# Vision transformer tower with final norm, sparse attention and lookup feed-forward

A Trainium2 kernel in raw Bass, and a series of changes to it. Each change is traced through the code, then its result is given.

`build_tower` runs `DEPTH` layers over groups of `G = 4` images. The tensor engine follows the list `plan`, while the scalar, vector and GpSimd engines run their own unrolled bodies in matching order. Scores go through `PAIR[0]`, transposed scores through `PAIR[1]`, the front products and the transposed maxima through the two `FR` banks, and the other products of a group through the two `WK` banks, where `fplace` and `place` give each use a bank and a number. Most hand-overs use a `Count` semaphore: `upto` waits for completions of a given pass, and for a PSUM bank a matching `taken` count gives the buffer back. `build_norm`, `build_attention` and `build_ffn` follow with the same scheme; the last one weighs `act_in` unit by unit before it accumulates the output in `OT`.

## The inputs

The reference program's inputs, by name, type and shape:

~~~text
x: float32 [64, 3, 224, 224]
cls_tok: float32 [1, 1, 128]
L0_tok_conv_w: float32 [768, 128]
L0_tok_conv_b: float32 [128]
L0_tok_cls_token: float32 [1, 1, 128]
L0_tok_pos_embed: float32 [1, 197, 128]
L0_tok_ln1_w: float32 [4, 128]
L0_tok_ln1_b: float32 [4, 128]
L0_tok_qkv_w: float32 [4, 128, 384]
L0_tok_qkv_b: float32 [4, 384]
L0_tok_proj_w: float32 [4, 128, 128]
L0_tok_proj_b: float32 [4, 128]
L0_tok_ln2_w: float32 [4, 128]
L0_tok_ln2_b: float32 [4, 128]
L0_tok_fc1_w: float32 [4, 128, 256]
L0_tok_fc1_b: float32 [4, 256]
L0_tok_fc2_w: float32 [4, 256, 128]
L0_tok_fc2_b: float32 [4, 128]
L0_tok_norm_w: float32 [128]
L0_tok_norm_b: float32 [128]
L0_attn_Wq: float32 [128, 128]
L0_attn_Wk: float32 [128, 128]
L0_attn_Wv: float32 [128, 128]
L0_attn_Wo: float32 [128, 128]
L0_attn_pW1: float32 [64, 1]
L0_attn_pb1: float32 [64]
L0_attn_pW2: float32 [1, 64]
L0_attn_pb2: float32 [1]
L0_ffn_Wq: float32 [128, 1024]
L0_ffn_bq: float32 [1024]
L0_ffn_keys: float32 [8, 2, 64, 64]
L0_ffn_w_down: float32 [4096, 128]
L0_ffn_w_up: float32 [4096, 128]
~~~

## The kernel

This version passes the check below. Parts that the changes do not touch are left out, as marked.

~~~python
from contextlib import ExitStack
import concourse.bass as bass
from concourse import mybir
ALU = mybir.AluOpType
ACT = mybir.ActivationFunctionType
AX = mybir.AxisListType
F32 = mybir.dt.float32
DIM = 128
HEADS = 8
HD = DIM // HEADS
HID = 256
PATCHES = 196
TOK = PATCHES + 1
C = 99
W = 2 * C
KC = 3 * 16 * 16 // 128
G = 4
EPS = 1e-5
PARTS = 3
QPARTS, KPARTS = (0, 0, 0, 1, 1, 2), (0, 1, 2, 0, 1, 0)
STACK = len(QPARTS) * HD
QW, KW, VW, PW, F1W, F2W = 0, 128, 256, 384, 640, 896
VB, PB, F2B = 1152, 1280, 1408
LN1W, LN1B, LN2W, LN2B, QB, KB, F1B = 1536, 1537, 1538, 1539, 1540, 1541, 1542
NW = 1544
class Count:
    made = []
    def __init__(self, sem, per):
        self.sem, self.per = sem, per
        Count.made.append(self)
    def after(self, it, k):
        return it * self.per + (k + 1)
def start(nc):
# ... lines 34 to 39 left out
def build_tower(nc, ctx, B, DEPTH, x_in, base_in, convw_in, layer_in, h, ident):
    NG = B // G
    sb = lambda name, shape: ctx.enter_context(nc.sbuf_tensor(name, shape, F32))
    sem = lambda name: ctx.enter_context(nc.semaphore(name))
    XB = 3
    with ExitStack() as c2:
        xbuf = c2.enter_context(nc.sbuf_tensor("xbuf", [128, XB, KC, W], F32))
        convw = c2.enter_context(nc.sbuf_tensor("convw", [128, KC, DIM], F32))
        base = c2.enter_context(nc.sbuf_tensor("base", [C, 2, 2, DIM], F32))
        emb = [c2.enter_context(nc.psum_tensor(f"emb{i}", [C, 2, DIM], F32)) for i in range(2)]
# ... lines 50 to 84 left out
    NPAIR = 2
    with ExitStack() as c2:
        sb = lambda name, shape, dt=F32: c2.enter_context(nc.sbuf_tensor(name, shape, dt))
# ... lines 88 to 102 left out
        mparts = sb("mparts", [C, G, 2, PARTS, HEADS], BF16)
        mrows = sb("mrows", [PARTS * HEADS, G, W], BF16)
        probs = sb("probs", [C, 4, 2, 2, W])
        oraw = sb("oraw", [128, 2, 2, W])
        rsum = sb("rsum", [C, 2, 2, 4])
        o = sb("o", [C, G, 2, DIM])
        oT = sb("oT", [128, G, W])
        gT = sb("gT", [128, G // 2, 2, 2, W])
        PAIR = [c2.enter_context(nc.psum_tensor(f"PAIR{i}", [C, 2, 512], F32)) for i in range(NPAIR)]
        FR = [c2.enter_context(nc.psum_tensor(f"FR{i}", [128, 512], F32)) for i in range(2)]
        WK = [c2.enter_context(nc.psum_tensor(f"WK{i}", [128, 512], F32)) for i in range(2)]
        EARLY = 2
        FRONT_AT = {(2, 2): 0, (3, 0): 1, (3, 3): 2}
        plan = []
        late = [("S", j, p) for j in range(EARLY, G) for p in range(4)]
        for i in range(G + 1):
            for p in range(4):
                plan += [late.pop(0)] if late else []
                if i < G:
                    plan.append(("ST", i, p))
                if p == 0 and i >= 1:
                    plan.append(("av", i - 1, 1))
                if p == 1 and i in (1, 2):
                    plan.append(("max", EARLY + i - 1))
                if p == 2 and i < G:
                    plan.append(("av", i, 0))
                if p == 3 and i >= 1:
                    plan.append(("turn", i - 1))
                if (i, p) in FRONT_AT:
                    plan.append(("front", FRONT_AT[i, p]))
        after = [("next S", j, p) for j in range(EARLY) for p in range(4)]
        for a in range(G // 2):
            plan += [("oT", a), ("proj", a)]
        plan += [after.pop(0), after.pop(0)]
        for a in range(G // 2):
            for piece in (("ln2", a), ("f1", a, 0), ("f1", a, 1)):
                plan += [piece, after.pop(0)]
        plan += [("next max", 0), ("f2", 0), ("f2", 1), ("next max", 1)]
        assert EARLY == 2 and G == 4
        SEAT = {"S": 0, "ST": 1}
        uses = [u for u in plan if u[0] not in ("S", "ST", "front", "max", "next S", "next max") and not (u[0] == "av" and u[2] == 1)]
        assert len(uses) % 2 == 0
        place = {u: (n % 2, n // 2) for n, u in enumerate(uses)}
        fuses = [("ln1", a) for a in range(G // 2)] + [(name, a) for a in range(G // 2) for name in ("q", "k", "v")]
        fuses += [("max", j) for j in range(G)]
        fplace = {u: (n % 2, n // 2) for n, u in enumerate(fuses)}
        work_ready = [Count(sem(f"work_ready{b}"), len(uses) // 2) for b in range(2)]
        work_taken = [Count(sem(f"work_taken{b}"), len(uses) // 2) for b in range(2)]
        front_ready = [Count(sem(f"front_ready{b}"), len(fuses) // 2) for b in range(2)]
        front_taken = [Count(sem(f"front_taken{b}"), len(fuses) // 2) for b in range(2)]
        wts_loaded = sem("wts_loaded")
        filled = sem("filled")
# ... lines 155 to 173 left out
        block = c2.enter_context(nc.Block())
        def steps(eng, front, rest_of_front=None):
            with eng.Fori(0, DEPTH) as layer:
                eng.wait_ge(wts_loaded, layer * 16 + 16)
                eng.sem_inc(spare, 1)
                front(layer * (NG + 1), 0, 0)
                with eng.Fori(0, NG // 2) as pair:
                    for par in range(2):
                        g = pair * 2 + par
                        yield layer * NG + g, layer * (NG + 1) + g, g * G, (g + 1) % NG * G, par
                if rest_of_front:
                    rest_of_front(layer * (NG + 1) + NG, 0)
        def upto(eng, count, it, k):
            eng.wait_ge(count.sem, count.after(it, k))
        def ready(eng, it, *use):
            b, n = place[use]
            upto(eng, work_ready[b], it, n + 1)
            return WK[b]
        def taken(eng, it, *use):
            b, n = place[use]
            upto(eng, work_taken[b], it, n + 1)
# ... lines 195 to 209 left out
        def is_fready(*use):
            return front_ready[fplace[use][0]].sem
        def is_ftaken(*use):
            return front_taken[fplace[use][0]].sem
        def is_ready(*use):
            return work_ready[place[use][0]].sem
        def is_taken(*use):
            return work_taken[place[use][0]].sem
# ... lines 218 to 264 left out
        def _(pe):
# ... lines 266 to 272 left out
            def rows(ps, a, src, col, done):
# ... lines 274 to 278 left out
                mm.then_inc(done, 1)
            def front(f, piece):
                if piece == 0:
                    for a in range(G // 2):
                        turn_norm(ffree(pe, f, "ln1", a), f, 0, a, is_fready("ln1", a))
                    return
                a = piece - 1
                assert fplace["q", a][0] == fplace["ln1", a][0]
                for name, col in (("q", QW), ("k", KW)):
                    nc.tensor.matmul(ffree(pe, f, name, a)[:, 0:2 * W], wts[:, col:col + 128], yT[:, 0, 2 * a:2 * a + 2, :],
                                     start=True, stop=True).then_inc(is_fready(name, a), 1)
                rows(ffree(pe, f, "v", a), a, yT[:, 0], VW, is_fready("v", a))
# ... lines 291 to 308 left out
            def attend(it, f, par, j, half):
# ... lines 310 to 315 left out
                for kc in range(2):
                    keys = C if kc == 0 else TOK - C
                    for g in range(4):
                        hd = 4 * half + g
                        mm = nc.tensor.matmul(ps[32 * g:32 * g + 32, half * W:half * W + W], vaug[0:keys, par, j, kc, hd, :],
                                              probs[0:keys, hd // 2, hd % 2, kc, :], start=(kc == 0), stop=(kc == 1),
                                              skip_group_check=True)
                mm.then_inc(av_half.sem if half == 0 else is_ready("av", j, 0), 1)
            def turn(it, j):
                ps = free(pe, it, "turn", j)
# ... lines 326 to 331 left out
            def turn_max(f, j):
                ps = ffree(pe, f, "max", j)
                upto(pe, msplit, f, 5 * j + 5)
                for qc in range(2):
                    mm = nc.tensor.transpose(ps[:].bitcast(BF16)[0:PARTS * HEADS, qc * 100:qc * 100 + C],
                                             mparts[:, j, qc].rearrange("p n h -> p (n h)"), identb[0:C, 0:C])
                mm.then_inc(is_fready("max", j), 1)
            def layer_front(f, img, par):
                for piece in range(3):
                    front(f, piece)
                maxima(f, par, range(EARLY))
            def maxima(f, par, images):
                for j in images:
                    for p in range(4):
                        scores(f, par, j, p)
                    turn_max(f, j)
            for it, f, img, next_img, par in steps(pe, layer_front, lambda f, par: maxima(f, par, range(EARLY, G))):
                for step in plan:
# ... lines 350 to 366 left out
                    elif what == "oT":
                        ps = free(pe, it, "oT", a)
                        for j in (2 * a, 2 * a + 1):
                            taken(pe, it, "turn", j)
                            for c in range(2):
                                mm = nc.tensor.transpose(ps[:, (j % 2) * W + c * C:(j % 2) * W + c * C + C], o[:, j, c, :], ident[0:C, 0:C])
                        mm.then_inc(is_ready("oT", a), 1)
                    elif what == "proj":
                        taken(pe, it, "oT", a)
# ... lines 376 to 378 left out
                    elif what == "f1":
# ... lines 380 to 382 left out
                        nc.tensor.matmul(ps[:, 0:2 * W], wts[:, F1W + 128 * hh:F1W + 128 * hh + 128],
                                         yT[:, 1, 2 * a:2 * a + 2, :], start=True, stop=True).then_inc(is_ready("f1", a, hh), 1)
                    elif what == "f2":
                        ps = free(pe, it, "f2", a)
# ... lines 387 to 397 left out
        def _(act):
            A = nc.scalar
            def front(f, piece):
                if piece == 0:
                    for a in range(G // 2):
                        ps = fready(act, f, "ln1", a)
                        A.activation(flat(yT[:, 0, 2 * a:2 * a + 2, :]), ps[:, 0:2 * W], ACT.Identity,
                                     scale=wts[:, LN1W:LN1W + 1], bias=wts[:, LN1B:LN1B + 1]).then_inc(is_ftaken("ln1", a), 1)
                    return
                a = piece - 1
                for s in stacked:
                    upto(act, s, f, 0)
                for t, (name, b) in enumerate((("q", QB), ("k", KB))):
                    ps = fready(act, f, name, a)
                    A.activation(flat(parts[:, t, 0, 2 * a:2 * a + 2, :]), ps[:, 0:2 * W], ACT.Identity,
                                 bias=wts[:, b:b + 1]).then_inc(high_done.sem, 1)
            def copy_max(f, j):
                ps = fready(act, f, "max", j)
                upto(act, max_stacked[j], f, 0)
                A.copy(mrows[:, j].rearrange("p (q w) -> p q w", q=2),
                       ps[:].bitcast(BF16)[0:PARTS * HEADS, 0:200].rearrange("p (q w) -> p q w", q=2)[:, :, 0:C]
                       ).then_inc(is_ftaken("max", j), 1)
            def layer_front(f, img, par):
                for piece in range(3):
                    front(f, piece)
                for j in range(EARLY):
                    copy_max(f, j)
            def rest_of_front(f, par):
                for j in range(EARLY, G):
                    copy_max(f, j)
            for it, f, img, next_img, par in steps(act, layer_front, rest_of_front):
                for i in range(G + 1):
                    for p in range(4):
                        if i < G:
                            ps = seat_ready(act, it, "ST", i, p)
                            if i >= 1 and p == 0:
                                upto(act, av_half, it, i)
                            if i >= 1 and p == 2:
                                ready(act, it, "av", i - 1, 0)
                            A.activation(probs[:, p].rearrange("p h k w -> p h (k w)"), ps[:, :, 0:2 * W], ACT.Exp,
                                         scale=float(HD) ** -0.5).then_inc(pair_taken[SEAT["ST"]].sem, 1)
                        if p == 0 and i >= 1:
                            ps = ready(act, it, "av", i - 1, 0)
                            if i >= 3:
                                ready(act, it, "turn", i - 3)
                            A.copy(oraw[:, (i - 1) % 2].rearrange("p h w -> p (h w)"), ps[:, 0:2 * W]
                                   ).then_inc(is_taken("av", i - 1, 0), 1)
                        if p == 1 and i in (1, 2):
                            copy_max(f, EARLY + i - 1)
                        if (i, p) in FRONT_AT:
                            front(f + 1, FRONT_AT[i, p])
                for a in range(G // 2):
                    ps = ready(act, it, "oT", a)
                    A.copy(flat(oT[:, 2 * a:2 * a + 2, :]), ps[:, 0:2 * W]).then_inc(is_taken("oT", a), 1)
                for a in range(G // 2):
                    ps = ready(act, it, "ln2", a)
                    A.activation(flat(yT[:, 1, 2 * a:2 * a + 2, :]), ps[:, 0:2 * W], ACT.Identity,
                                 scale=wts[:, LN2W:LN2W + 1], bias=wts[:, LN2B:LN2B + 1]).then_inc(is_taken("ln2", a), 1)
                    for hh in range(2):
                        ps = ready(act, it, "f1", a, hh)
                        A.activation(flat(gT[:, a, hh]), ps[:, 0:2 * W], ACT.Gelu,
                                     bias=wts[:, F1B + hh:F1B + hh + 1]).then_inc(is_taken("f1", a, hh), 1)
                for j in range(EARLY):
                    copy_max(f + 1, j)
        @block.vector
        def _(dve):
            V = nc.vector
# ... lines 465 to 468 left out
            def statistics(it, img, n):
                for j in range(G):
                    for c in range(2):
                        V.bn_stats(stats[:, n, j, c, :], h[:, img + j, c, :]).then_inc(stats_done[n].sem, 1)
                upto(dve, stats_done[n], it, 2 * G)
                dve.sem_inc(spare, 1)
                for j in range(G):
                    for c in range(2):
                        agg = V.bn_aggr(mv[:, n, j, c, :], stats[:, n, j, c, :])
                agg.then_inc(mv_done[n].sem, 1)
            def normalise(it, img, n):
                upto(dve, rstd_done[n], it, 1)
                for j in range(G):
                    for c in range(2):
                        zz = V.tensor_scalar(z[:, n, j, c, :], h[:, img + j, c, :], mv[:, n, j, c, 0:1],
                                             rstd[:, n, j, c:c + 1], ALU.subtract, ALU.mult)
                    zz.then_inc(z_done[n].sem, 1)
            def front(f, par, a):
                pair = slice(2 * a, 2 * a + 2)
                for t, (name, b) in enumerate((("q", QB), ("k", KB))):
                    n = 2 * a + t
                    upto(dve, high_done, f, n + 1)
                    ps = FR[fplace[(name, a)][0]]
                    part = lambda i: flat(parts[:, t, i, pair, :])
                    rs = flat(rest[:, t])
                    V.scalar_tensor_tensor(rs, ps[:, 0:2 * W], wts[:, b:b + 1], part(0), ALU.add, ALU.subtract
                                           ).then_inc(is_ftaken(name, a), 1)
                    ftaken(dve, f, name, a)
                    V.tensor_copy(part(1), rs).then_inc(mid_done.sem, 1)
                    upto(dve, mid_done, f, n + 1)
                    V.tensor_tensor(part(2), rs, part(1), ALU.subtract).then_inc(low_done.sem, 1)
                    upto(dve, low_done, f, n + 1)
                ps = fready(dve, f, "v", a)
                for jj in range(2):
                    vv = V.tensor_tensor(
                        vaug[:, par, 2 * a + jj, :, :, 0:HD],
                        ps[0:C, jj * 256:jj * 256 + 256].rearrange("p (n h e) -> p n h e", n=2, h=HEADS),
                        wts[0:C, VB:VB + 128].rearrange("p (n h e) -> p n h e", n=1, h=HEADS).to_broadcast([C, 2, HEADS, HD]),
                        ALU.add)
                vv.then_inc(is_ftaken("v", a), 1)
            def layer_front(f, img, par):
# ... lines 510 to 513 left out
                for j in range(EARLY):
                    maxima(f, j)
            def maxima(f, j, pairs=range(4)):
                for p in pairs:
                    ps = seat_ready(dve, f, "S", j, p)
                    V.tensor_reduce(negmax[:, j, :, 2 * p:2 * p + 2].rearrange("p q h -> p h q"),
                                    ps[:, :, 0:2 * W].rearrange("p h (q k) -> p h q k", q=2)[:, :, :, 0:TOK],
                                    axis=AX.X, op=ALU.max, negate=True).then_inc(pair_taken[SEAT["S"]].sem, 1)
            def rest_of_front(f, par):
                for j in range(EARLY, G):
                    maxima(f, j)
            def add_to_h(it, img, name, n, a):
                if a == 0:
                    upto(dve, bias_added[n], it, 1)
                ps = ready(dve, it, name, a)
                hp = h[:, bass.ds(img + 2 * a, 2), :, :].rearrange("p i c d -> p (i c d)")
                V.tensor_tensor(hp, hp, ps[0:C, :], ALU.add).then_inc(is_taken(name, a), 1)
            for it, f, img, next_img, par in steps(dve, layer_front, rest_of_front):
                dve.sem_inc(spare, 1)
                for j in range(EARLY, G):
                    maxima(f, j)
                statistics(f + 1, next_img, 0)
                for i in range(G):
                    if i >= 1:
                        taken(dve, it, "turn", i - 1)
                    ps = ready(dve, it, "turn", i)
                    pv = ps[0:C, :].rearrange("p (n e) -> p n e", e=32)
                    V.reciprocal(rsum[:].rearrange("p q h g -> p (q h g)"), pv[:, :, HD]).then_inc(rsum_done.sem, 1)
                    upto(dve, rsum_done, it, i + 1)
                    V.tensor_tensor(o[:, i].rearrange("p q (h e) -> p (q h) e", e=HD), pv[:, :, 0:HD],
                                    rsum[:].rearrange("p q h (g o) -> p (q h g) o", o=1).to_broadcast([C, 2 * HEADS, HD]),
                                    ALU.mult).then_inc(is_taken("turn", i), 1)
                    if i == 0:
                        normalise(f + 1, next_img, 0)
                    if i in (1, 2):
                        front(f + 1, 1 - par, i - 1)
                for a in range(G // 2):
                    add_to_h(it, img, "proj", 0, a)
                taken(dve, it, "proj", G // 2 - 1)
                dve.sem_inc(spare, 1)
                statistics(it, img, 1)
                maxima(f + 1, 0, [0, 1])
                normalise(it, img, 1)
                maxima(f + 1, 0, [2, 3])
                maxima(f + 1, 1)
                for a in range(G // 2):
                    add_to_h(it, img, "f2", 1, a)
                taken(dve, it, "f2", G // 2 - 1)
                dve.sem_inc(spare, 1)
        @block.gpsimd
        def _(pool):
            P = nc.gpsimd
            P.memset(neghalf[:], -0.5).then_inc(filled, 1)
            P.memset(rstd[:], 0.0).then_inc(filled, 1)
            pool.wait_ge(filled, 6)
            def deviations(it, n):
                upto(pool, mv_done[n], it, 1)
                pool.sem_inc(spare, 1)
                P.tensor_scalar(rstd[:, n], mv[:, n, :, :, 1], EPS, None, ALU.add).then_inc(veps_done[n].sem, 1)
                upto(pool, veps_done[n], it, 1)
                P.tensor_tensor(rstd[:, n], rstd[:, n], neghalf[:], ALU.pow).then_inc(rstd_done[n].sem, 1)
            def add_bias(img, n, col):
                pool.sem_inc(spare, 1)
                hp = h[:, bass.ds(img, G), :, :].rearrange("p i c d -> p (i c) d")
                P.tensor_tensor(hp, hp, wts[0:C, col:col + 128].rearrange("p (n d) -> p n d", n=1)
                                .to_broadcast([C, 2 * G, DIM]), ALU.add).then_inc(bias_added[n].sem, 1)
            def split_max(f, j):
                seat_taken(pool, f, "S", j, 3)
                pool.sem_inc(spare, 1)
                m = negmax[:, j]
                for n, op in enumerate((lambda: P.tensor_copy(mparts[:, j, :, 0], m),
                                        lambda: P.tensor_tensor(mrest[:, 0], m, mparts[:, j, :, 0], ALU.subtract),
                                        lambda: P.tensor_copy(mparts[:, j, :, 1], mrest[:, 0]),
                                        lambda: P.tensor_tensor(mrest[:, 1], mrest[:, 0], mparts[:, j, :, 1], ALU.subtract),
                                        lambda: P.tensor_copy(mparts[:, j, :, 2], mrest[:, 1]))):
                    op().then_inc(msplit.sem, 1)
                    upto(pool, msplit, f, 5 * j + n + 1)
                    pool.sem_inc(spare, 1)
            def layer_front(f, img, par):
                deviations(f, 0)
                for j in range(EARLY):
                    split_max(f, j)
            def rest_of_front(f, par):
                for j in range(EARLY, G):
                    split_max(f, j)
            for it, f, img, next_img, par in steps(pool, layer_front, rest_of_front):
                upto(pool, z_done[0], f, G)
                add_bias(img, 0, PB)
                rest_of_front(f, par)
                deviations(f + 1, 0)
                deviations(it, 1)
                split_max(f + 1, 0)
                upto(pool, z_done[1], it, G)
                add_bias(img, 1, F2B)
                split_max(f + 1, 1)
def build_norm(nc, B, normw_in, cls_in, h):
    with ExitStack() as ctx:
        sb = lambda name, shape: ctx.enter_context(nc.sbuf_tensor(name, shape, F32))
        sem = lambda name: ctx.enter_context(nc.semaphore(name))
        wb = sb("norm_wb", [C, 2, DIM])
        stats = sb("n_stats", [C, G, 2, 6])
        mv = sb("n_mv", [C, G, 2, 2])
        rstd = sb("n_rstd", [C, G, 2])
# ... lines 617 to 629 left out
        def _(sp):
            sp.dma_start(wb[:], normw_in).then_inc(loaded, 16)
            sp.wait_ge(shifted.sem, shifted.after(B // G, 0))
            sp.dma_start(h[C - 1:C, :, 1, :], cls_in).then_inc(cls_stored, 16)
            sp.wait_ge(cls_stored, 16)
        @block.vector
        def _(dve):
            dve.wait_ge(loaded, 16)
            with dve.Fori(0, B // G) as it:
                for j in range(G):
                    for c in range(2):
                        nc.vector.bn_stats(stats[:, j, c, :], h[:, it * G + j, c, :]).then_inc(stats_done.sem, 1)
                dve.wait_ge(stats_done.sem, stats_done.after(it, 2 * G))
                dve.sem_inc(spare, 1)
                for j in range(G):
                    for c in range(2):
                        agg = nc.vector.bn_aggr(mv[:, j, c, :], stats[:, j, c, :])
                agg.then_inc(mv_done.sem, 1)
                dve.wait_ge(rstd_done.sem, rstd_done.after(it, 1))
                for j in range(G):
                    for c in range(2):
                        zz = nc.vector.tensor_scalar(z[:, 0, j, c, :], h[:, it * G + j, c, :], mv[:, j, c, 0:1],
                                                     rstd[:, j, c:c + 1], ALU.subtract, ALU.mult)
                zz.then_inc(z_done.sem, 1)
                dve.wait_ge(z_done.sem, z_done.after(it, 1))
                row = lambda n: wb[:, n:n + 1, :].to_broadcast([C, 2 * G, DIM])
                nc.vector.tensor_tensor(z[:, 1].rearrange("p j c d -> p (j c) d"), z[:, 0].rearrange("p j c d -> p (j c) d"),
                                        row(0), ALU.mult).then_inc(scaled.sem, 1)
                dve.wait_ge(scaled.sem, scaled.after(it, 1))
                nc.vector.tensor_tensor(h[:, bass.ds(it * G, G), :, :].rearrange("p j c d -> p (j c) d"),
                                        z[:, 1].rearrange("p j c d -> p (j c) d"), row(1), ALU.add).then_inc(shifted.sem, 1)
        @block.gpsimd
        def _(pool):
            nc.gpsimd.memset(neghalf[:], -0.5).then_inc(filled, 1)
            pool.wait_ge(filled, 1)
            with pool.Fori(0, B // G) as it:
                pool.wait_ge(mv_done.sem, mv_done.after(it, 1))
                pool.sem_inc(spare, 1)
                nc.gpsimd.tensor_scalar(rstd[:], mv[:, :, :, 1], EPS, None, ALU.add).then_inc(veps_done.sem, 1)
                pool.wait_ge(veps_done.sem, veps_done.after(it, 1))
                nc.gpsimd.tensor_tensor(rstd[:], rstd[:], neghalf[:], ALU.pow).then_inc(rstd_done.sem, 1)
AQ, AK, AV, AO = 0, 128, 256, 384
AMASK = 640
ANW = 648
TOPK = W // 10
SEG = 2 * HEADS
def build_attention(nc, B, attw_in, h, ident):
    with ExitStack() as ctx:
        sb = lambda name, shape: ctx.enter_context(nc.sbuf_tensor(name, shape, F32))
        sem = lambda name: ctx.enter_context(nc.semaphore(name))
# ... lines 680 to 697 left out
        SC = [ctx.enter_context(nc.psum_tensor(f"a_SC{i}", [C, 512], F32)) for i in range(2)]
        WT = [ctx.enter_context(nc.psum_tensor(f"a_WT{i}", [C, 512], F32)) for i in range(2)]
        OT = ctx.enter_context(nc.psum_tensor("a_OT", [128, 512], F32))
        PR = ctx.enter_context(nc.psum_tensor("a_PR", [C, 512], F32))
        ZK = ctx.enter_context(nc.psum_tensor("a_ZK", [128, 512], F32))
        QV = ctx.enter_context(nc.psum_tensor("a_QV", [128, 512], F32))
# ... lines 704 to 735 left out
        def upto(eng, count, n, k):
            eng.wait_ge(count.sem, count.after(n, k))
        @block.sync
        def _(sp):
            sp.dma_start(wts[:], attw_in).then_inc(loaded, 16)
        @block.tensor
        def _(pe):
            def front(n):
                upto(pe, z_done, n, 1)
                upto(pe, k_taken, n, 0)
                for c in range(2):
                    mm = nc.tensor.transpose(z_ps[:, c * C:c * C + C], z[:, c, :], ident[0:C, 0:C])
                mm.then_inc(z_turned.sem, 1)
                upto(pe, zT_done, n, 1)
                upto(pe, v_taken, n, 0)
                nc.tensor.matmul(q_ps, wts[:, AQ:AQ + 128], zT[:], start=True, stop=True).then_inc(q_ready.sem, 1)
                nc.tensor.matmul(k_ps, wts[:, AK:AK + 128], zT[:], start=True, stop=True).then_inc(k_ready.sem, 1)
                upto(pe, q_taken, n, 1)
                upto(pe, k_taken, n, 1)
                for hd in range(HEADS):
                    if hd >= 2:
                        upto(pe, mag_done, n, hd - 1)
                    for c in range(2):
                        mm = nc.tensor.matmul(SC[hd % 2][:, c * W:c * W + W], qm[:, hd, c * C:c * C + C], kT[:],
                                              start=True, stop=True)
                    mm.then_inc(scores_ready.sem, 1)
# ... lines 762 to 810 left out
        def _(act):
            def front(n, par):
                upto(act, z_turned, n, 1)
                upto(act, v_ready, n, 0)
                nc.scalar.copy(zT[:], z_ps).then_inc(zT_done.sem, 1)
                upto(act, q_ready, n, 1)
                for hd in range(HEADS):
                    cp = nc.scalar.activation(qm[:, hd], q_ps, ACT.Identity, scale=wts[:, AMASK + hd:AMASK + hd + 1])
                cp.then_inc(q_taken.sem, 1)
                upto(act, k_ready, n, 1)
                nc.scalar.copy(kT[:], k_ps).then_inc(k_taken.sem, 1)
# ... lines 822 to 832 left out
            def back(n):
# ... lines 834 to 840 left out
                act.sem_inc(spare, 1)
                nc.scalar.copy(oT[:].rearrange("p k w -> p (k w)"), OT[:, 0:2 * W]).then_inc(oT_taken.sem, 1)
            act.wait_ge(loaded, 16)
            act.wait_ge(filled, 2)
# ... lines 845 to 858 left out
        def _(dve):
            V = nc.vector
            def statistics(n, img):
                for c in range(2):
                    V.bn_stats(stats[:, c, :], h[:, img, c, :]).then_inc(stats_done.sem, 1)
                upto(dve, stats_done, n, 2)
                dve.sem_inc(spare, 1)
                for c in range(2):
                    agg = V.bn_aggr(mv[:, c, :], stats[:, c, :])
                agg.then_inc(mv_done.sem, 1)
            def normalise(n, img):
                upto(dve, rstd_done, n, 1)
                upto(dve, z_turned, n, 0)
                dve.sem_inc(spare, 1)
                for c in range(2):
                    zz = V.tensor_scalar(z[:, c, :], h[:, img, c, :], mv[:, c, 0:1], rstd[:, c:c + 1], ALU.subtract, ALU.mult)
                zz.then_inc(z_done.sem, 1)
# ... lines 876 to 890 left out
            def coefficients(n, par):
# ... lines 892 to 900 left out
                )):
                    step().then_inc(coef_done.sem, 1)
                    upto(dve, coef_done, n, k + 1)
            def pick(n, par, next_img, first=False):
                upto(dve, mag_done, n, HEADS)
                dve.sem_inc(spare, 1)
# ... lines 907 to 935 left out
        def _(pool):
            def deviations(n):
                upto(pool, mv_done, n, 1)
                pool.sem_inc(spare, 1)
                nc.gpsimd.tensor_scalar(rstd[:], mv[:, :, 1], EPS, None, ALU.add).then_inc(veps_done.sem, 1)
                upto(pool, veps_done, n, 1)
                nc.gpsimd.tensor_tensor(rstd[:], rstd[:], neghalf[:], ALU.pow).then_inc(rstd_done.sem, 1)
            def weigh(n, par):
                upto(pool, coef_done, n, 7)
                pool.sem_inc(spare, 1)
                nc.gpsimd.tensor_tensor(wgt[:], mag[:, par], left[:, par], ALU.subtract).then_inc(kept.sem, 1)
                upto(pool, kept, n, 1)
                nc.gpsimd.tensor_tensor(wgt[:], wgt[:], small[:, 5:6, :].rearrange("p o s -> p s o").to_broadcast([C, SEG, W]),
                                        ALU.mult).then_inc(scaled.sem, 1)
# ... lines 950 to 961 left out
FK = 64
TK = 8
NP = 32
TG = 36
GROUPS = ((0, 32), (32, 64), (64, C))
UNIT = 16
def build_ffn(nc, B, ffnq_in, ffnk_in, ffnb_in, iota_in, wdown_in, wup_in, h, ident):
    BF16 = mybir.dt.bfloat16
    U32 = mybir.dt.uint32
    R = SEG * TK
# ... lines 972 to 976 left out
    with ExitStack() as ctx:
        sb = lambda name, shape, dt=F32: ctx.enter_context(nc.sbuf_tensor(name, shape, dt))
        sem = lambda name: ctx.enter_context(nc.semaphore(name))
        bank = lambda name: ctx.enter_context(nc.psum_tensor(name, [128, 512], F32))
# ... lines 981 to 1012 left out
        WK = [bank(f"f_WK{i}") for i in range(2)]
        IN = [bank(f"f_IN{i}") for i in range(2)]
        AA = [bank(f"f_AA{i}") for i in range(2)]
        OT = bank("f_OT")
        BK = OT[:, 256:512]
        SLOTS = (AA, IN)
# ... lines 1019 to 1045 left out
        def upto(eng, count, it, k):
            eng.wait_ge(count.sem, count.after(it, k))
        def ready(eng, it, use):
            b, n = place[use]
            upto(eng, work_ready[b], it, n + 1)
            return WK[b]
        def taken(eng, it, use):
            b, n = place[use]
            upto(eng, work_taken[b], it, n + 1)
# ... lines 1055 to 1058 left out
        with ExitStack() as c2:
            qt = c2.enter_context(nc.sbuf_tensor("f_qt", [FK, 2 * HEADS, DIM], F32))
            kt = c2.enter_context(nc.sbuf_tensor("f_kt", [FK, 2 * HEADS, FK], F32))
            bt = c2.enter_context(nc.sbuf_tensor("f_bt", [FK, 2 * HEADS, C], F32))
            numbers = c2.enter_context(nc.sbuf_tensor("f_numbers", [128, 128], F32))
# ... lines 1064 to 1104 left out
        def _(pe):
# ... lines 1106 to 1117 left out
            def turn_cols(fr):
                ps = free(pe, fr, "idx")
                upto(pe, cols_done, fr, 1)
                for k in range(3):
                    mm = nc.tensor.transpose(ps[:, k * C:k * C + C], cols[:, k, :], ident[0:C, 0:C])
                mm.then_inc(work_ready[place["idx"][0]].sem, 1)
# ... lines 1124 to 1130 left out
            def weights(n, g):
                upto(pe, hot_done, n, g + 1)
                upto(pe, hotp_done[g], n, 3)
                for u, (gu, t0, t1) in enumerate(units):
# ... lines 1135 to 1139 left out
                    for t in range(t0, t1):
                        tt = t - GROUPS[g][0]
                        col = (t - t0) * NP
                        for c in range(2):
                            for pt in range(3):
                                mm = nc.tensor.matmul(SLOTS[u % 2][c][:, col:col + NP], hot[64 * c:64 * c + 64, g % 2, :, tt],
                                                      hotp[64 * c:64 * c + 64, g % 2, pt, :, tt],
                                                      start=(pt == 0), stop=(pt == 2))
# ... lines 1148 to 1150 left out
            turn_cols(0)
            with steps(pe) as it:
                for par in range(2):
                    n = it * 2 + par
                    scores(n + 1, 1 - par)
                    inner(n, par)
                    for g in range(len(GROUPS)):
                        weights(n, g)
                    for i in range(2):
                        upto(pe, aa_taken[i], n, aa_taken[i].per)
                    upto(pe, added, n, 0)
                    for k in range(NP):
                        if k == NP // 4:
                            turn_cols(n + 1)
                        mm = nc.tensor.matmul(OT[:, 0:W], wu[:, k, :], act_in[:, k, :], start=(k == 0), stop=(k == NP - 1))
                    mm.then_inc(out_ready.sem, 1)
                    upto(pe, out_taken, n, 1)
                    for c in range(2):
                        mm = nc.tensor.transpose(BK[0:C, c * 128:c * 128 + 128], outT[:, c * C:c * C + C], ident[:])
                    mm.then_inc(back_ready.sem, 1)
        @block.scalar
        def _(act):
            def copy_z(fr, par):
                ps = ready(act, fr, "z")
                nc.scalar.copy(zT[:, par, :], ps[:, 0:W]).then_inc(work_taken[place["z"][0]].sem, 1)
# ... lines 1176 to 1180 left out
            with steps(act) as it:
                for par in range(2):
# ... lines 1183 to 1186 left out
                    for k in range(NP // 2):
                        upto(act, inner_ready, n, k + 1)
                        nc.scalar.activation(act_in[:, 2 * k:2 * k + 2, :].rearrange("p n w -> p (n w)"), IN[k % 2][:, 0:2 * W],
                                             ACT.Relu).then_inc(inner_taken.sem, 1)
                    exps(n + 1)
                    upto(act, out_ready, n, 1)
# ... lines 1193 to 1197 left out
        def _(dve):
            V = nc.vector
# ... lines 1200 to 1210 left out
            def statistics(fr, img):
                for c in range(2):
                    V.bn_stats(stats[:, c, :], h[:, img, c, :]).then_inc(stats_done.sem, 1)
                upto(dve, stats_done, fr, 2)
                dve.sem_inc(spare, 1)
                for c in range(2):
                    agg = V.bn_aggr(mv[:, c, :], stats[:, c, :])
                agg.then_inc(mv_done.sem, 1)
            def normalise(fr, img):
                upto(dve, rstd_done, fr, 1)
                for c in range(2):
                    zz = V.tensor_scalar(z[:, c, :], h[:, img, c, :], mv[:, c, 0:1], rstd[:, c:c + 1], ALU.subtract, ALU.mult)
                zz.then_inc(z_done.sem, 1)
# ... lines 1224 to 1300 left out
            def hot_cols(n, g):
                t0 = GROUPS[g][0]
                V.tensor_tensor(hotc[:, g % 2], idx[:, 1:2, t0:t0 + TG].to_broadcast([128, NP, TG]), iota[:, 0:NP, :],
                                ALU.is_equal).then_inc(hotc_done[g].sem, 1)
            def hot_rows(n, g):
                t0 = GROUPS[g][0]
                if g >= 2:
                    unhurried(dve, n, g)
                V.tensor_tensor(hot[:, g % 2], idx[:, 0:1, t0:t0 + TG].to_broadcast([128, 128, TG]), iota[:],
                                ALU.is_equal).then_inc(hot_done.sem, 1)
            def first_hots(n):
                hot_cols(n, 0)
                hot_cols(n, 1)
                hot_rows(n, 0)
            def weigh(n, g):
                if g == 0:
                    upto(dve, inner_taken, n, NP // 2)
                for u, (gu, t0, t1) in enumerate(units):
                    if gu != g:
                        continue
                    upto(dve, aa_ready[u % 2], n, u // 2 + 1)
                    for c in range(2):
                        sl = act_in[:, :, c * C + t0:c * C + t1]
                        last = V.tensor_tensor(sl, sl, SLOTS[u % 2][c][:, 0:(t1 - t0) * NP].rearrange("p (t n) -> p n t", n=NP),
                                               ALU.mult)
                    last.then_inc(aa_taken[u % 2].sem, 1)
            dve.wait_ge(filled, 3)
            dve.wait_ge(big_loaded, 48)
            statistics(0, 0)
            normalise(0, 0)
            copy_scores(0)
            best_keys(0)
            statistics(1, 1)
            normalise(1, 1)
            for stage in (key_numbers, best_pairs, pair_numbers, ranks, numbers_at_ranks, add_up, places, split_cols):
                stage(0)
            first_hots(0)
            assert n_step[0] == dve_step.per, n_step
            with steps(dve) as it:
                for par in range(2):
                    n = it * 2 + par
                    fr = n + 1
                    copy_scores(fr)
                    best_keys(fr)
                    hot_rows(n, 1)
                    upto(dve, hotp_done[0], n, 3)
                    hot_cols(n, 2)
                    key_numbers(fr)
                    statistics(fr + 1, (fr + 1) % B)
                    best_pairs(fr)
                    weigh(n, 0)
                    pair_numbers(fr)
                    hot_rows(n, 2)
                    weigh(n, 1)
                    ranks(fr)
                    normalise(fr + 1, (fr + 1) % B)
                    numbers_at_ranks(fr)
                    weigh(n, 2)
                    add_up(fr)
                    places(fr)
                    split_cols(fr)
                    first_hots(fr)
                    upto(dve, back_ready, n, 1)
                    hp = h[:, bass.ds(n, 1), :, :].rearrange("p i c d -> p (i c d)")
                    V.tensor_tensor(hp, hp, BK[0:C, 0:2 * DIM], ALU.add).then_inc(added.sem, 1)
                    upto(dve, added, n, 1)
                    dve.sem_inc(spare, 1)
        @block.gpsimd
        def _(pool):
            def deviations(fr):
                upto(pool, mv_done, fr, 1)
                pool.sem_inc(spare, 1)
                nc.gpsimd.tensor_scalar(rstd[:], mv[:, :, 1], EPS, None, ALU.add).then_inc(veps_done.sem, 1)
                upto(pool, veps_done, fr, 1)
                nc.gpsimd.tensor_tensor(rstd[:], rstd[:], neghalf[:], ALU.pow).then_inc(rstd_done.sem, 1)
# ... lines 1376 to 1397 left out
def build(nc, B, DEPTH, x_in, base_in, convw_in, layer_in, ident_in, normw_in, cls_in, attw_in, ffnq_in, ffnk_in, ffnb_in, iota_in, wdown_in, wup_in, out, stage=9):
    with ExitStack() as ctx:
        h = ctx.enter_context(nc.sbuf_tensor("h", [C, B, 2, DIM], F32))
        ident = ctx.enter_context(nc.sbuf_tensor("ident", [128, 128], F32))
        ident_loaded = ctx.enter_context(nc.semaphore("ident_loaded"))
# ... lines 1403 to 1414 left out
        with ExitStack() as c2:
            stored = c2.enter_context(nc.semaphore("stored"))
# ... lines 1417 to 1425 left out
def lay_out(inputs, B):
# ... lines 1427 to 1440 left out
    L = g("qkv_w").shape[0]
# ... lines 1442 to 1466 left out
    SH = 2 * HEADS
# ... lines 1468 to 1476 left out
def kernel(**inputs):
    import concourse.bacc as bacc
    from concourse.bass_utils import run_bass_kernel_spmd
    B = inputs["x"].shape[0]
    arrays = lay_out(inputs, B)
    nc = bacc.Bacc("TRN2", target_bir_lowering=False, num_devices=1)
    aps = {name: nc.dram_tensor(name, a.shape, mybir.dt.from_np(a.dtype), kind="ExternalInput").ap()
           for name, a in arrays.items()}
    out = nc.dram_tensor("out", (B, W, DIM), F32, kind="ExternalOutput").ap()
# ... lines 1486 to 1488 left out
~~~

## The check

Each version is built for the chip and then run in the instruction-level simulator with its race detector on. The run must end, and the outputs must be finite and agree with the reference within bounds. A version can fail by a data race (a PSUM bank conflict among them), a semaphore race, a deadlock, NaN or inf, wrong values, a read of memory that it has not written, or a refusal by the build. The simulator fills memory that was never written with NaN and refuses most reads of bytes that still belong to an earlier tile.

## Change 1, to the kernel above

~~~diff
--- before.py
+++ after.py
@@ -1312,12 +1312,11 @@
                 hot_cols(n, 0)
                 hot_cols(n, 1)
                 hot_rows(n, 0)
-            def weigh(n, g):
-                if g == 0:
-                    upto(dve, inner_taken, n, NP // 2)
-                for u, (gu, t0, t1) in enumerate(units):
-                    if gu != g:
-                        continue
+            def weigh(n, *which):
+                for u in which:
+                    _, t0, t1 = units[u]
+                    if u == 0:
+                        upto(dve, inner_taken, n, NP // 2)
                     upto(dve, aa_ready[u % 2], n, u // 2 + 1)
                     for c in range(2):
                         sl = act_in[:, :, c * C + t0:c * C + t1]
~~~

The change makes `weigh` take indices into `units` instead of a group number, and moves the `inner_taken` wait to unit 0. Two things are to be checked: whether that wait still precedes every product written into `act_in`, and whether the arguments at the calls of `weigh` cover all of `units`, so that `aa_taken` reaches the counts the tensor engine waits for.

The vector engine's first call in a pass is `weigh(n, 0)`. Inside it, `if u == 0:` places `upto(dve, inner_taken, n, NP // 2)` ahead of every product, and that asks for all 16 `ACT.Relu` writes of `act_in`. The first place holds.

The calls still read `weigh(n, 0)`, `weigh(n, 1)` and `weigh(n, 2)`, so they now name units 0, 1 and 2. A unit fills `(t1 - t0) * NP` of 512 bank columns, at most 16 tokens (`UNIT = 16`), so groups of 32, 32 and 35 tokens make 2 + 2 + 3 = 7 units. The old loop raised `aa_taken[0]` four times and `aa_taken[1]` three times per pass. Now units 0 and 2 raise the first twice, and unit 1 raises the second once.

Units 1, 3 and 5 share `SLOTS[1]`. Unit 3 can follow unit 1's product, but unit 5 needs unit 3's product, the second increment of `aa_taken[1]`, and no call makes it. The tensor engine stops there, before `out_ready` and `back_ready`. The scalar engine waits at `upto(act, out_ready, n, 1)` and the vector engine's pass ends at `upto(dve, back_ready, n, 1)`, so no later `weigh` runs: deadlock.

Verdict: it deadlocks.

Result: the version deadlocked.

~~~text
DeadlockException: Deadlock detected!
simulate(): machine quiescent with 43 timeline(s) still parked — deadlock:
  core 0 I-7058: parked on DeviceAcquire { device: Engine { engine: PE, component: WAIT_STAGE }, role: OTHER, parts: DeviceParts { mask: 65535, mode: 0 } }
  core 0 I-7058: parked on SemWait { wait: SyncWait { sync_type: semaphore, id: 220, ant_name: Some("f_aa_taken1"), wait_mode: sem_ge_reg, wait_value: None, wait_reg: Some("PE_tmp_6756") }, receive_overhead_ns: 29 }
  core 0 I-7059: parked on DeviceAcquire { device: Engine { engine: PE, component: WAIT_STAGE }, role: OTHER, parts: DeviceParts { mask: 65535, mode: 0 } }
  core 0 I-7060: parked on DeviceAcquire { device: Engine { engine: PE, component: WAIT_STAGE }, role: OTHER, parts: DeviceParts { mask: 65535, mode: 0 } }
[cut]
~~~

## Change 2, to the kernel above

~~~diff
--- before.py
+++ after.py
@@ -117,7 +117,7 @@
         late = [("S", j, p) for j in range(EARLY, G) for p in range(4)]
         for i in range(G + 1):
             for p in range(4):
-                plan += [late.pop(0)] if late else []
+                plan += [late.pop(0) for _ in range(2) if late]
                 if i < G:
                     plan.append(("ST", i, p))
                 if p == 0 and i >= 1:
~~~

The change lets each step of `plan` take up to two entries of `late` instead of one, so the score matmuls of images 2 and 3 are issued earlier. Two things are to be checked: whether every `scores` call still waits on `pair_taken` before rewriting its `PAIR` seat, and whether the vector engine's `maxima` calls can drain those seats without needing a later step of `plan`.

`late` holds eight entries, images 2 and 3 with four pairs each. Two per step empty it at the end of round 0 instead of round 1, and the order stays (2, 0) to (3, 3). Each entry carries its own `j` and `p`, and all use `PAIR[0]` by `SEAT["S"]`. The diff alters no line of `scores` or `maxima`, so each call's wait names the same reduction as before. `uses` leaves out `"S"`, so `place` is unchanged too. The first place holds.

After one `sem_inc` on `spare`, the vector engine's body runs `for j in range(EARLY, G):` and `maxima(f, j)`. These are eight reductions in that order, each made of one `seat_ready`, one `V.tensor_reduce` and one increment of `pair_taken[SEAT["S"]]`. Nothing stands between them, and the first `ready(dve, it, "turn", i)` comes after all eight. Each score is therefore drained with nothing further from `plan`.

The inputs are there as well. Images 2 and 3 are both produced by `front` with `a = 1`, through `slice(2 * a, 2 * a + 2)`, and `("S", 2, 0)` already needed that in the first step. Earlier reductions let `split_max` and the vector engine's `statistics` start sooner.

Verdict: it passes the check.

Result: the version passed the check.

## Change 3, to the kernel above

~~~diff
--- before.py
+++ after.py
@@ -122,8 +122,8 @@
                     plan.append(("ST", i, p))
                 if p == 0 and i >= 1:
                     plan.append(("av", i - 1, 1))
-                if p == 1 and i in (1, 2):
-                    plan.append(("max", EARLY + i - 1))
+                if p in (1, 3) and i == 1:
+                    plan.append(("max", EARLY + p // 2))
                 if p == 2 and i < G:
                     plan.append(("av", i, 0))
                 if p == 3 and i >= 1:
~~~

The change moves the tensor engine's `("max", 3)` step from round 2 to the end of round 1, leaving the scalar engine's `copy_max` calls in place. Two things are to be checked: whether `msplit` can reach image 3's count while the tensor engine waits in `turn_max`, and whether the uses of each `FR` bank still follow `fplace` order on both engines.

In step (1, 3), `late.pop(0)` gives its eighth entry, `("S", 3, 3)`, and `("max", 3)` is appended after it. `turn_max` then waits for 5 * 3 + 5 = 20 `msplit` increments of `f`. GpSimd makes the last five in `split_max(f, 3)`, which waits on `seat_taken(pool, f, "S", j, 3)`. The vector engine runs all eight `maxima` reductions before its first wait for a `turn`. Ahead of that split GpSimd's body needs only `z_done[0]` of `f`, written before the body, `add_bias`, and image 2's split. Nothing in this chain needs a tensor step after (1, 3), so the count arrives.

`fuses` has twelve uses on alternating banks, so `("max", 2)` and `("max", 3)` are the sixth uses of `FR[0]` and `FR[1]`. `("max", 3)` needs `("max", 1)` taken, and the scalar engine did that with `copy_max(f + 1, j)` at the end of the body before, or in `layer_front`.

After it the tensor engine touches only `PAIR` and `WK` until `("front", 0)` at (2, 2). The scalar engine calls `copy_max(f, 3)` at (2, 1), before its own `front` at (2, 2). Both engines keep `fplace` order on each bank.

Verdict: it passes the check.

Result: the version passed the check.

## Change 4, to the kernel above

~~~diff
--- before.py
+++ after.py
@@ -112,7 +112,7 @@
         FR = [c2.enter_context(nc.psum_tensor(f"FR{i}", [128, 512], F32)) for i in range(2)]
         WK = [c2.enter_context(nc.psum_tensor(f"WK{i}", [128, 512], F32)) for i in range(2)]
         EARLY = 2
-        FRONT_AT = {(2, 2): 0, (3, 0): 1, (3, 3): 2}
+        FRONT_AT = (1, 2, 3)
         plan = []
         late = [("S", j, p) for j in range(EARLY, G) for p in range(4)]
         for i in range(G + 1):
@@ -128,15 +128,14 @@
                     plan.append(("av", i, 0))
                 if p == 3 and i >= 1:
                     plan.append(("turn", i - 1))
-                if (i, p) in FRONT_AT:
-                    plan.append(("front", FRONT_AT[i, p]))
+            if i in FRONT_AT:
+                plan.append(("front", FRONT_AT.index(i)))
         after = [("next S", j, p) for j in range(EARLY) for p in range(4)]
         for a in range(G // 2):
-            plan += [("oT", a), ("proj", a)]
+            plan += [("oT", a), after.pop(0), ("proj", a)]
         plan += [after.pop(0), after.pop(0)]
         for a in range(G // 2):
-            for piece in (("ln2", a), ("f1", a, 0), ("f1", a, 1)):
-                plan += [piece, after.pop(0)]
+            plan += [("ln2", a), after.pop(0), ("f1", a, 0)] + ([after.pop(0)]) + [("f1", a, 1)]
         plan += [("next max", 0), ("f2", 0), ("f2", 1), ("next max", 1)]
         assert EARLY == 2 and G == 4
         SEAT = {"S": 0, "ST": 1}
@@ -444,8 +443,8 @@
                                    ).then_inc(is_taken("av", i - 1, 0), 1)
                         if p == 1 and i in (1, 2):
                             copy_max(f, EARLY + i - 1)
-                        if (i, p) in FRONT_AT:
-                            front(f + 1, FRONT_AT[i, p])
+                    if i in FRONT_AT:
+                        front(f + 1, FRONT_AT.index(i))
                 for a in range(G // 2):
                     ps = ready(act, it, "oT", a)
                     A.copy(flat(oT[:, 2 * a:2 * a + 2, :]), ps[:, 0:2 * W]).then_inc(is_taken("oT", a), 1)
@@ -530,9 +529,10 @@
                 V.tensor_tensor(hp, hp, ps[0:C, :], ALU.add).then_inc(is_taken(name, a), 1)
             for it, f, img, next_img, par in steps(dve, layer_front, rest_of_front):
                 dve.sem_inc(spare, 1)
-                for j in range(EARLY, G):
-                    maxima(f, j)
+                maxima(f, 2)
                 statistics(f + 1, next_img, 0)
+                maxima(f, 3)
+                normalise(f + 1, next_img, 0)
                 for i in range(G):
                     if i >= 1:
                         taken(dve, it, "turn", i - 1)
@@ -543,18 +543,17 @@
                     V.tensor_tensor(o[:, i].rearrange("p q (h e) -> p (q h) e", e=HD), pv[:, :, 0:HD],
                                     rsum[:].rearrange("p q h (g o) -> p (q h g) o", o=1).to_broadcast([C, 2 * HEADS, HD]),
                                     ALU.mult).then_inc(is_taken("turn", i), 1)
-                    if i == 0:
-                        normalise(f + 1, next_img, 0)
-                    if i in (1, 2):
-                        front(f + 1, 1 - par, i - 1)
+                    for a in range(G // 2):
+                        if i + 1 == FRONT_AT[a + 1]:
+                            front(f + 1, 1 - par, a)
                 for a in range(G // 2):
+                    maxima(f + 1, 0, [a])
                     add_to_h(it, img, "proj", 0, a)
                 taken(dve, it, "proj", G // 2 - 1)
                 dve.sem_inc(spare, 1)
                 statistics(it, img, 1)
-                maxima(f + 1, 0, [0, 1])
+                maxima(f + 1, 0, [2, 3])
                 normalise(it, img, 1)
-                maxima(f + 1, 0, [2, 3])
                 maxima(f + 1, 1)
                 for a in range(G // 2):
                     add_to_h(it, img, "f2", 1, a)
@@ -599,8 +598,9 @@
             for it, f, img, next_img, par in steps(pool, layer_front, rest_of_front):
                 upto(pool, z_done[0], f, G)
                 add_bias(img, 0, PB)
-                rest_of_front(f, par)
+                split_max(f, 2)
                 deviations(f + 1, 0)
+                split_max(f, 3)
                 deviations(it, 1)
                 split_max(f + 1, 0)
                 upto(pool, z_done[1], it, G)
~~~

The change issues the `front` pieces at the ends of rounds 1, 2 and 3, and re-interleaves `next S`, `maxima`, `normalise` and `split_max`. Two things are to be checked: whether each `next S` entry is matched by one vector-engine reduction in the same order, and whether every `FR` use that `ffree` counts for `("ln1", 1)` of `f + 1` is issued before that wait.

`after` holds eight `next S` entries. The new plan takes one between `oT` and `proj` for each `a`, two after both, and two for each `a` around `f1`: 2 + 2 + 4 = 8. The vector engine calls `maxima(f + 1, 0, [a])` for pairs 0 and 1, then `[2, 3]`, then image 1. That is eight reductions in the same order, so the first place holds.

`fuses` puts six uses on `FR[1]`: `("ln1", 1)`, `("k", 0)`, `("q", 1)`, `("v", 1)`, `("max", 1)` and `("max", 3)`. `("ln1", 1)` of `f + 1` therefore needs six takings in `f`, and the sixth is `copy_max(f, 3)`.

`("front", 0)` now ends round 1, but `("max", 3)` still stands at `p == 1` of round 2. At that `ffree` the tensor engine finds five takings and waits for the sixth. The sixth reads a transpose that it issues only later. The scalar engine, also at the end of round 1, sits in `front(f + 1, 0)` waiting for the `("ln1", 1)` transposes, with `copy_max(f, 3)` behind it. Each waits for the other on `FR[1]`: deadlock.

Verdict: it deadlocks.

Result: the version deadlocked.

~~~text
DeadlockException: Deadlock detected!
simulate(): machine quiescent with 7 timeline(s) still parked — deadlock:
  Core 0: PE waits for ACT, ACT waits for PE.
  The program has branches, so an instruction said to be still to come may never run.
  Core 0: PE is stuck at I-1890 (RegisterAlu, just before kernel.py:270): front_taken1 (Sem116) is 6 and must be >= 7. ACT I-2899 (Activation, kernel.py:403) adds 1 on each pass of its loop, and ACT is stuck in that loop at I-3011; 17 more instructions would add to it.
  Core 0: ACT is stuck at I-3011 (Activation, kernel.py:403): front_ready1 (Sem114) is 6 and must be >= 8. PE I-1573 (Matmult, kernel.py:270) adds 1 on each pass of its loop, and PE is stuck in that loop at I-1890; 17 more instructions would add to it.
[cut]
~~~

## Change 5, to the kernel above

~~~diff
--- before.py
+++ after.py
@@ -1160,7 +1160,7 @@
                         upto(pe, aa_taken[i], n, aa_taken[i].per)
                     upto(pe, added, n, 0)
                     for k in range(NP):
-                        if k == NP // 4:
+                        if k == NP * 3 // 4:
                             turn_cols(n + 1)
                         mm = nc.tensor.matmul(OT[:, 0:W], wu[:, k, :], act_in[:, k, :], start=(k == 0), stop=(k == NP - 1))
                     mm.then_inc(out_ready.sem, 1)
~~~

The change moves `turn_cols(n + 1)` from a quarter to three quarters of the way through the `NP` accumulating matmuls into `OT`. Two things are to be checked: whether the transposes of `cols` leave the open accumulation in `OT[:, 0:W]` untouched, and whether the matmuls issued before `turn_cols` depend on nothing that waits for the `idx` transposes.

`turn_cols` writes `ps[:, k * C:k * C + C]`, columns 0 to 296 of the bank that `free(pe, fr, "idx")` returns, one of `WK`. `OT` is its own `[128, 512]` float32 tensor, a whole 2 KiB bank. The Trainium skill's page on PSUM says that a clearing write resets `has_written` only in the bank holding its output. The sum opened at `k == 0` in `OT[:, 0:W]` keeps its bits and data, and `k == 24` adds onto `k == 23`.

The matmuls now issued ahead of `turn_cols` are `k` = 8 to 23. They read `wu[:, k, :]` and `act_in[:, k, :]`, and outside `turn_cols` the loop has no wait. The last writers of `act_in` are the products in `weigh`, covered before the loop by `upto(pe, aa_taken[i], n, aa_taken[i].per)`. `upto(pe, added, n, 0)` covers the earlier use of `OT`. None of these 16 matmuls waits for `idx`.

`turn_cols` still falls before the last matmul, since 24 < 32, and is the loop's only `WK` use. The order of `WK` uses and its place ahead of `out_ready` stay the same, and its wait on `cols_done` holds back fewer matmuls than before.

Verdict: it passes the check.

Result: the version passed the check.

## Change 6, to the kernel above

~~~diff
--- before.py
+++ after.py
@@ -132,11 +132,10 @@
                     plan.append(("front", FRONT_AT[i, p]))
         after = [("next S", j, p) for j in range(EARLY) for p in range(4)]
         for a in range(G // 2):
-            plan += [("oT", a), ("proj", a)]
+            plan += [("oT", a), after.pop(0), ("proj", a)]
         plan += [after.pop(0), after.pop(0)]
         for a in range(G // 2):
-            for piece in (("ln2", a), ("f1", a, 0), ("f1", a, 1)):
-                plan += [piece, after.pop(0)]
+            plan += [("ln2", a), after.pop(0), ("f1", a, 0)] + ([after.pop(0)]) + [("f1", a, 1)]
         plan += [("next max", 0), ("f2", 0), ("f2", 1), ("next max", 1)]
         assert EARLY == 2 and G == 4
         SEAT = {"S": 0, "ST": 1}
@@ -530,9 +529,10 @@
                 V.tensor_tensor(hp, hp, ps[0:C, :], ALU.add).then_inc(is_taken(name, a), 1)
             for it, f, img, next_img, par in steps(dve, layer_front, rest_of_front):
                 dve.sem_inc(spare, 1)
-                for j in range(EARLY, G):
-                    maxima(f, j)
+                maxima(f, 2)
                 statistics(f + 1, next_img, 0)
+                maxima(f, 3)
+                normalise(f + 1, next_img, 0)
                 for i in range(G):
                     if i >= 1:
                         taken(dve, it, "turn", i - 1)
@@ -543,11 +543,10 @@
                     V.tensor_tensor(o[:, i].rearrange("p q (h e) -> p (q h) e", e=HD), pv[:, :, 0:HD],
                                     rsum[:].rearrange("p q h (g o) -> p (q h g) o", o=1).to_broadcast([C, 2 * HEADS, HD]),
                                     ALU.mult).then_inc(is_taken("turn", i), 1)
-                    if i == 0:
-                        normalise(f + 1, next_img, 0)
                     if i in (1, 2):
                         front(f + 1, 1 - par, i - 1)
                 for a in range(G // 2):
+                    maxima(f + 1, 0, [a])
                     add_to_h(it, img, "proj", 0, a)
                 taken(dve, it, "proj", G // 2 - 1)
                 dve.sem_inc(spare, 1)
@@ -599,8 +598,9 @@
             for it, f, img, next_img, par in steps(pool, layer_front, rest_of_front):
                 upto(pool, z_done[0], f, G)
                 add_bias(img, 0, PB)
-                rest_of_front(f, par)
+                split_max(f, 2)
                 deviations(f + 1, 0)
+                split_max(f, 3)
                 deviations(it, 1)
                 split_max(f + 1, 0)
                 upto(pool, z_done[1], it, G)
~~~

The change interleaves `next S` with `oT` and `proj`, adds `maxima(f + 1, 0, [a])` before each `proj` addition, and moves `normalise` and `split_max` calls. Two things are to be checked: whether `normalise(f + 1, next_img, 0)` can get `rstd_done` at its new place, and whether each `next S` result is reduced exactly once, keeping `pair_taken` in step with `PAIR`.

`normalise(f + 1, next_img, 0)` waits for `rstd_done[0]`, raised by GpSimd in `deviations(f + 1, 0)`. Ahead of that GpSimd needs `z_done[0]` of `f`, written before this body, and `split_max(f, 2)`, which follows the reductions of `maxima(f, 2)`. Then it needs `mv_done[0]` from `statistics(f + 1, next_img, 0)`. The vector engine issues both before `normalise`, so the first place holds.

`plan` has eight `next S` entries, all on `PAIR[0]`. The vector engine reduces pairs 0 and 1 of image 0 with `maxima(f + 1, 0, [a])`, but `maxima(f + 1, 0, [0, 1])` after `statistics(it, img, 1)` is still there. Pairs 0 and 1 are reduced twice, ten reductions for eight scores.

The first reduction of pair 1 frees the seat, and after `proj` 1 the tensor engine writes pair 2 into `PAIR[0]`. The second reduction of pair 0 waits in `seat_ready` for a count that pair 0 reached long before, so it passes and reads `PAIR[0]`. No wait orders that read against pair 2's matmuls. The Trainium skill's page on PSUM calls two engines on one bank and quadrant a collision with wrong data, so this is a data race.

Verdict: it fails with a data race.

Result: the version failed with a data race.

~~~text
PsumBankConflict: PSUM bank conflict (core 0): DVE READ(PAIR0) and the earlier PE WRITE(PAIR0) both use PSUM bank 0, partitions 0-31, and nothing orders them: the earlier instruction is PE instruction #1050 and engine DVE is only synchronized with PE instructions through #1048. Two engines may not access one 2048-byte PSUM bank within the same 32-partition quadrant at the same time, reads included and whether or not their bytes overlap (here partitions 0-98 on PE and 0-98 on DVE): the bank is one single-ported RAM per partition and the hardware does not arbitrate. On trn2 the NEFF runs to completion and NRT reports TRAINIUM_NC_ERROR_TYPE_PSUM_COLLISION (NRT_EXEC_COMPLETED_WITH_ERR, code 1004), a colliding read can return corrupted data and a colliding Activation or DVE write is mostly dropped; measured for every pairing of a PE write, an Activation read or write and a DVE read or write in one block, clean across quadrants and across banks. Order the two with a semaphore wait, or put them on different banks. (neuron-cc's scheduler fences such pairs, in a pass concourse does not run; Tile serializes the accesses to each PSUM bank.)
[cut]
~~~
